# A change to a kernel

A Trainium2 kernel in raw Bass. Each change is traced through the code before it is run; then its result is given, and at the end why.

## The inputs

From the reference program:

~~~python
kernel_name = 'mk_xattn_seq_d2_seqx_r4_4d7997'
~~~

The reference program's inputs, by name, type and shape:

~~~text
x: float32 [64, 128, 256]
ctx_1024: float32 [64, 128, 256]
L0_xattn_ln_q_g: float32 [256]
L0_xattn_ln_q_b: float32 [256]
L0_xattn_ln_k_g: float32 [256]
L0_xattn_ln_k_b: float32 [256]
L0_xattn_ln_v_g: float32 [256]
L0_xattn_ln_v_b: float32 [256]
L0_xattn_Wq: float32 [16, 64, 256]
L0_xattn_Wk: float32 [16, 64, 256]
L0_xattn_Wv: float32 [16, 64, 256]
L0_xattn_fc_w: float32 [256, 1024]
L0_xattn_fc_b: float32 [256]
L0_xattn_rel_bias: float32 [1023]
L0_xattn_ln2_g: float32 [256]
L0_xattn_ln2_b: float32 [256]
L0_xattn_W1: float32 [1024, 256]
L0_xattn_b1: float32 [1024]
L0_xattn_W2: float32 [256, 1024]
L0_xattn_b2: float32 [256]
L1_xattn_Wq: float32 [256, 256]
L1_xattn_bq: float32 [256]
L1_xattn_Wk: float32 [256, 16]
L1_xattn_bk: float32 [16]
L1_xattn_Wv: float32 [256, 16]
L1_xattn_bv: float32 [16]
L1_xattn_Wo: float32 [256, 256]
L1_xattn_bo: float32 [256]
L1_xattn_Wg: float32 [512, 256]
L1_xattn_bg: float32 [256]
L1_xattn_rms_w: float32 [256]
~~~

## The kernel

This version passes the check below. Parts that the changes do not touch are left out, as marked.

~~~python
from contextlib import ExitStack
import numpy as np
import concourse.bass as bass
from concourse import mybir
F32 = mybir.dt.float32
F32R = mybir.dt.float32r
ALU = mybir.AluOpType
ACT = mybir.ActivationFunctionType
P = 128
HI, LO = 0, 1
BANKS, BANK = 8, 512
class Bank:
    tile, giver = None, None
    def __getitem__(self, key):
        return self.tile[key]
    def give(self, token):
        self.giver = token
class Step:
    def __init__(self, engine, name, value, by, work, after, place):
        self.engine, self.name, self.value, self.by, self.work = engine, name, value, by, work
        self.after, self.place = after, place
class Steps:
    ENGINES = ("sync", "tensor", "vector", "scalar", "gpsimd")
    TABLE = {"gelu": "gelu", "exps0": "exp", "exps1": "exp", "tanh": "exp"}
    LENGTH = dict(
        x_turned=0.43, c_turned=0.43, rawc_turned=0.43, h_turned=0.43, x2_turned=0.43, proj_qk=1.31, proj_v=1.31,
        proj_kv1=1.2, proj_q1=1.75, scores=1.0, scores1=0.45, probs0_turned=0.43, probs1_turned=0.43, pv=1.0,
        pv1=1.0, fc=1.35, w1=1.35, w2=1.45, out_mm=2.6, center=0.43,
score_max0=0.85, score_max1=0.85, neg_max0=0.08, neg_max1=0.08, sum_inv0=0.1, sum_inv1=0.1, k_out=0.8, v_out=0.6, probs0_out_v=0.6, probs1_out_v=0.6, o_lo=0.6, x_lo=0.6, c_lo=0.6, h_lo=0.6,
        hid_hi=0.6, hid_lo=1.15, o1_out=0.33, k1_out=0.25, ag=0.6, gate=0.15, x_hat=0.4, x1=0.6, x2=0.6,
        ln0_stats=0.6, ln2_stats=0.3, x_norm=0.33, c_norm=0.33, h_norm=0.33, kblock_lo=1.05, q1_lo=1.6,
# ... lines 32 to 38 stand in the diff
    ISSUE = 0.1
    def __init__(self, nc, ctx, tiles):
        self.nc, self.ctx, self.tiles = nc, ctx, tiles
        self.sem, self.count, self.engine_of = {}, {}, {}
        self.steps = []
        self.queue = {e: [] for e in self.ENGINES}
        self.place = 0.0
    def step(self, engine, name, work, after=(), by=1):
        if name not in self.sem:
            self.sem[name] = self.ctx.enter_context(self.nc.semaphore(name))
            self.count[name], self.engine_of[name] = 0, engine
        assert self.engine_of[name] == engine
        self.count[name] += by
        after = [token for token in after if token is not None]
        self.steps.append(Step(engine, name, self.count[name], by, work, after, self.place))
        return name, self.count[name]
    def order(self):
# ... lines 56 to 63 left out
        free = [(0.0, i, None) for i in range(len(self.tiles))]
# ... lines 65 to 78 left out
        while left:
# ... lines 80 to 100 left out
            for t in s.after:
                if not isinstance(t, Bank):
                    waits.append(t)
                elif t.tile is None:
# ... lines 105 to 107 left out
                    if last_reader is not None:
                        waits.append(last_reader)
            if token in freed_by:
                free.append((ends[token] + self.HANDOVER, freed_by[token].index, token))
            self.queue[s.engine].append((s, waits))
        self.clock = clock
    def load(self, name, work, after=()):
        return self.step("sync", name, work, after, by=16)
    def replay(self, engine, eng):
        passed = {}
        for s, waits in self.queue[engine]:
            for name, value in waits:
                if passed.get(name, 0) < value:
                    passed[name] = value
                    eng.wait_ge(self.sem[name], value)
            s.work(eng).then_inc(self.sem[s.name], s.by)
def two_block_xattn(nc, t):
    NBATCH, SEQ, D = t["x"].shape
    GROUP = 2
    NG = NBATCH // GROUP
    KD = D // P
    TOK = GROUP * SEQ
    F = t["wq_t"].shape[1]
    H0 = 16
    HS = F // H0
    NC_F = F // P
    QUAD = BANK // SEQ
    NQ = H0 // QUAD
    QC = QUAD * HS // P
    QW = QUAD * HS
    H1 = 16
    HD = D // H1
    HPC = P // HD
# ... lines 141 to 147 left out
    with ExitStack() as ctx:
        S = Steps(nc, ctx, [ctx.enter_context(nc.psum_tensor(f"bank{i}", [P, BANK], F32)) for i in range(BANKS)])
        step, load = S.step, S.load
        def sb(name, shape, dt=F32):
            return ctx.enter_context(nc.sbuf_tensor(name, shape, dt))
        wq = sb("wq", [P, 2, KD, F], F32R)
        wk = sb("wk", [P, 2, KD, F], F32R)
        wv = sb("wv", [P, 2, KD, F], F32R)
        wfc = sb("wfc", [P, 2, NC_F, D], F32R)
# ... lines 157 to 168 stand in the diff
        winb = sb("winb", [P, SEQ])
        block_of = sb("block_of", [P, HPC])
        head_of = sb("head_of", [P, QUAD])
        ones = sb("ones", [P, P])
        half_exp = sb("half_exp", [P, 4])
# ... lines 174 to 188 stand in the diff
        normed = sb("normed", [P, NT, D])
        stats = sb("stats", [P, 4, 6])
        moments = sb("moments", [P, 4, 2])
        rstd = sb("rstd", [P, 4])
        stats2 = sb("stats2", [P, GROUP, 6])
        moments2 = sb("moments2", [P, GROUP, 2])
        rstd2 = sb("rstd2", [P, GROUP])
        xT = sb("xT", [P, 2, KD, TOK], F32R)
        cT = sb("cT", [P, 2, KD, TOK], F32R)
        hT = sb("hT", [P, 2, KD, TOK], F32R)
        rawcT = sb("rawcT", [P, KD, TOK])
# ... lines 200 to 203 left out
        NS = 4
        soft = sb("soft", [P, NS, QUAD, SEQ])
        softT = sb("softT", [P, NS, QUAD, SEQ])
# ... lines 207 to 211 left out
        HH = NC_F // 2
        hid = sb("hid", [P, HH, TOK])
        hidS = sb("hidS", [P, 2, HH, TOK], F32R)
        x2T = sb("x2T", [P, KD, TOK])
        UW = QUAD * HD
# ... lines 217 to 229 left out
        sumsq = sb("sumsq", [P, 1])
        rrms = sb("rrms", [P, 1])
        def f32(ap):
            return ap.bitcast(F32)
        def mm3(pe, out, stat, mov, first, last, **kw):
# ... lines 235 to 263 stand in the diff
            pool.memset(ident[:], 0.0)
            pool.memset(center[:], -1.0 / SEQ)
            pool.memset(winb[:], 0.0)
            pool.memset(block_of[:], 1.0)
            return pool.memset(vpad[:], 0.0)
        filled = step("gpsimd", "filled", pool_consts)
        def pool_select(pool):
# ... lines 271 to 276 left out
            return pool.affine_select(out=block_of[:], in_=block_of[:], compare_op=ALU.is_ge, fill=0.0, base=0,
                                      pattern=[[-HD, HPC]], channel_multiplier=1)
        selected = step("gpsimd", "selected", pool_select, [filled])
        def pool_select2(pool):
            pool.affine_select(out=winb[:], in_=winb[:], compare_op=ALU.is_ge, fill=MASKED,
                               base=WINDOW_HALF, pattern=[[-1, SEQ]], channel_multiplier=1)
            return pool.affine_select(out=block_of[:], in_=block_of[:], compare_op=ALU.is_ge, fill=0.0,
                                      base=HD - 1, pattern=[[HD, HPC]], channel_multiplier=-1)
# ... lines 285 to 344 stand in the diff
        col_read = [None, None]
# ... lines 346 to 364 stand in the diff
                for k in range(KD):
                    last = pe.matmul(bank[:, 0:D], wo_t[:, k * D + i * P:k * D + (i + 1) * P],
                                     wga[:, k * D:(k + 1) * D], start=(k == 0), stop=(k == KD - 1))
                return last
            token = step("tensor", "bias_mm", wo_wg, got + [bank])
            done = step("vector", "bias", lambda v, i=i, bank=bank: v.tensor_copy(
                wog[:, i, D:2 * D], bank[:, 0:D]), [token])
            bank.give(done)
        bank = Bank()
        for k in range(KD):
            made = step("vector", "bcol_made", lambda v, k=k: v.tensor_scalar(
                bcol[:, k % 2, :], ones[:], bo_col[:, k:k + 1], None, ALU.mult), [col_read[k % 2], consts])
            token = step("tensor", "bias_mm", lambda pe, k=k, bank=bank: pe.matmul(
                bank[:, 0:D], bcol[:, k % 2, :], wga[:, k * D:(k + 1) * D], start=(k == 0), stop=(k == KD - 1)),
# ... lines 379 to 395 stand in the diff
                for i, src in enumerate(sources):
                    last = v.bn_stats(st[:, i, :], src)
                return last
            a = step("vector", f"{tag}_stats", bn, after)
            def aggregate(v):
# ... lines 401 to 430 left out
        def fetch(g):
            s = g % 2
            done["x", (g,)] = load(f"load_x{s}", lambda sp: sp.dma_start(
                X[:, s, :, :], t["x"][g * GROUP:(g + 1) * GROUP].rearrange("b t d -> t b d")), [of("x1", g - 2)])
            done["c", (g,)] = load("load_c", lambda sp: sp.dma_start(
                C[:], t["ctx"][g * GROUP:(g + 1) * GROUP].rearrange("b t d -> t b d")),
                [of("c_norm", g - 1), of("rawc_turned", g - 1)])
        def front_stats(g):
            s = g % 2
            done["ln", (g,)] = layernorm_stats(
                "ln0", [X[:, s, b, :] for b in range(GROUP)] + [C[:, b, :] for b in range(GROUP)],
                stats, moments, rstd, [of("x", g), of("c", g), of("x_norm", g - 1), of("c_norm", g - 1)])
        def front_norm(g, which):
            name = "xc"[which]
            pieces, tokens = [], []
            for b in range(GROUP):
                src = X[:, g % 2, b, :] if which == 0 else C[:, b, :]
                slot, token = normalise(name, src, moments, rstd, which * GROUP + b, [of("ln", g)])
                pieces.append(slot)
                tokens.append(token)
            done[name + "_norm", (g,)] = tokens[-1]
            state[name, g] = pieces
        def front_turn(g, which):
            name, dst = "xc"[which], (xT, cT)[which]
            pieces = state.pop((name, g))
            bank, turned = to_feature_major(name, [normed[:, s, :] for s in pieces], [of(name + "_norm", g)])
# ... lines 457 to 459 left out
            lo = split_out(name, bank, lambda part: dst[:, part, :, :].rearrange("p k n -> p (k n)"), turned, readers)
            done[name + "T", (g,)] = lo
        def turn_raw(g):
            bank, turned = to_feature_major("rawc", [C[:, b, :] for b in range(GROUP)], [of("c", g)])
            done["rawc_turned", (g,)] = turned
            done["raw", (g,)] = step("scalar", "rawc_copy", lambda a: a.copy(
                rawcT[:].rearrange("p k n -> p (k n)"), bank[:]),
                                     [turned, of("proj_kv1", g - 1)])
            bank.give(done["raw", (g,)])
        def proj_kv1(g):
# ... lines 470 to 482 stand in the diff
            done["v1", (g,)] = step("vector", "k1_out", lambda v: v.tensor_tensor(
                v1[:, g % NK1, :, :], bank[:, TOK:TOK + GROUP * HD].rearrange("p (b e) -> p b e", b=GROUP),
                bv1[:].unsqueeze(1).broadcast_to([P, GROUP, HD]), ALU.add), [of("vpad", g - NK1, GROUP - 1)])
            bank.give(done["v1", (g,)])
        def proj_qk(g, Q):
            s = Q % 2
            for w, src, dst, bias, name in ((wq, xT, qT, bq, "q"), (wk, cT, kT, bk, "k")):
                bank = Bank()
                def mms(pe, w=w, src=src, bank=bank):
                    for c in range(QC):
                        cols = slice((Q * QC + c) * P, (Q * QC + c + 1) * P)
                        for k in range(KD):
# ... lines 495 to 501 stand in the diff
                        for c in range(QC):
                            i = Q * QC + c
# ... lines 504 to 510 stand in the diff
                            i = Q * QC + c
# ... lines 512 to 518 stand in the diff
        def prev_quad(g, Q):
            n = g * NQ + Q - 2
            return n // NQ, n % NQ
        def last_unit(g, Q):
            return g, 2 * Q + 1
        def proj_v(g, Q):
            s = Q % 2
            bank = Bank()
            def mms(pe):
                for b in range(GROUP):
                    for k in range(KD):
# ... lines 530 to 536 stand in the diff
        def biased_max(bank, bias_tile, scale, scored, slot):
            def add_max(v):
                for h in range(QUAD):
# ... lines 540 to 546 stand in the diff
        def exponentials(key):
            slot, scale, m = state[key]
            def exps(a):
                for h in range(QUAD):
                    last = a.activation(soft[:, slot, h, :], soft[:, slot, h, :], ACT.Exp,
                                        bias=neg_max[:, slot, h:h + 1], scale=scale,
                                        accum_out=row_sum[:, slot, h:h + 1])
                return last
            state[key] = (slot, step("scalar", "exps" + key[0][1], exps, [m]))
        def divide(key):
            slot, e = state[key]
            r = step("vector", "sum_inv" + key[0][1], lambda v: v.reciprocal(inv_sum[:, slot, :], row_sum[:, slot, :]), [e])
            state[key] = (slot, step("gpsimd", "norm_" + key[0], lambda p: p.tensor_tensor(
                soft[:, slot, :, :], soft[:, slot, :, :],
                inv_sum[:, slot, :].unsqueeze(2).broadcast_to([P, QUAD, SEQ]), ALU.mult), [e, r]))
        def turn_probs(block, slot, normed_token, on_scalar):
            bank = Bank()
            def transposes(pe):
                for h in range(QUAD):
# ... lines 566 to 577 stand in the diff
        def tiles(m):
            return m // 2, m % 2 * HS, [(c, b) for c in range(QC) for b in range(GROUP)]
        def scores(g, m):
            Q, r, which = tiles(m)
            s = Q % 2
            bank = Bank()
            def mms(pe):
                for h, (c, b) in enumerate(which):
# ... lines 586 to 588 left out
            mm = done["scores", (g, m)] = step("tensor", "scores", mms, [of("q", g, Q), of("k", g, Q), bank])
# ... lines 590 to 594 left out
        def pv0(g, Q):
            s = Q % 2
            bank = Bank()
            units = [(slot, token, r) for slot, token, r in
                     (state.pop(("a0", g, m)) + (tiles(m)[1],) for m in (2 * Q, 2 * Q + 1))]
            def mms(pe):
                for h, (c, b) in enumerate(tiles(2 * Q)[2]):
                    col = (b * QC + c) * SEQ
                    for slot, _, r in units:
                        last = pe.matmul(bank[r:r + HS, col:col + SEQ], V[:, s, b, c * P + r:c * P + r + HS],
                                         softT[:, slot, h, :], start=True, stop=True)
# ... lines 606 to 612 stand in the diff
            if Q == 0:
                state["fc"] = Bank()
            bank = state["fc"]
            token = state["oT"]
            def mms(pe):
                for b in range(GROUP):
                    for c in range(QC):
                        last = mm3(pe, bank[:, b * D:(b + 1) * D], lambda part: OT[:, part, b, c, :],
# ... lines 621 to 627 stand in the diff
            bank = state["fc"]
            xb = step("gpsimd", "x_plus_fcb", lambda p: p.tensor_tensor(
                X[:, s, :, :], X[:, s, :, :], fcb[:].unsqueeze(1).broadcast_to([P, GROUP, D]), ALU.add),
# ... lines 631 to 637 stand in the diff
            for b in range(GROUP):
                slot, token = normalise("h", xs[:, b, :], moments2, rstd2, b, [rs])
                pieces.append(slot)
                tokens.append(token)
            done["x1b", (g,)] = step("gpsimd", "x1_plus_b2", lambda p: p.tensor_tensor(
                xs, xs, b2[:].unsqueeze(1).broadcast_to([P, GROUP, D]), ALU.add), [tokens[-1], consts])
            state["h", g] = (pieces, tokens)
        def turn_h(g):
            pieces, tokens = state.pop(("h", g))
            bank, turned = to_feature_major("h", [normed[:, s, :] for s in pieces], tokens)
            for s in pieces:
                scratch_free[s] = turned
            lo = split_out("h", bank, lambda part: hT[:, part, :, :].rearrange("p k n -> p (k n)"), turned, [of("w1", g - 1, 1)])
            done["hT", (g,)] = lo
        def mlp_in(g, half, pair):
            bank = Bank()
            first = half * HH + pair * 2
            def mms(pe):
                for c in range(2):
                    for k in range(KD):
                        last = mm3(pe, bank[:, c * TOK:(c + 1) * TOK],
# ... lines 659 to 671 stand in the diff
            flat = hid[:].rearrange("p c n -> p (c n)")
            act = step("scalar", "gelu", lambda a: a.activation(flat, flat, ACT.Gelu), [state["hid"]])
            hi = step("vector", "hid_hi", lambda v: v.tensor_copy(
                hidS[:, HI, :, :].rearrange("p c n -> p (c n)"), flat), [act, state.get("w2_read")])
            lo = step("vector", "hid_lo", lambda v: v.tensor_tensor(
                hidS[:, LO, :, :].rearrange("p c n -> p (c n)"), flat,
                f32(hidS[:, HI, :, :]).rearrange("p c n -> p (c n)"), ALU.subtract), [hi, act])
            state["hid_read"] = lo
            state["hidS"] = lo
        def mlp_out(g, half, b):
            if half == 0 and b == 0:
                state["w2"] = Bank()
            bank = state["w2"]
            def mms(pe):
                for c in range(HH):
                    last = mm3(pe, bank[:, b * D:(b + 1) * D], lambda part: hidS[:, part, c, b * SEQ:(b + 1) * SEQ],
# ... lines 688 to 694 stand in the diff
            x2 = done["x2", (g,)] = step("vector", "x2", lambda v: v.tensor_tensor(flat, bank[:], flat, ALU.add),
                                         [state["w2_read"], of("x1b", g)])
            bank.give(x2)
        def turn_x2(g):
            bank, turned = to_feature_major("x2", [x1[:, g % 2, b, :] for b in range(GROUP)], [of("x2", g)])
            token = done["x2T", (g,)] = step("scalar", "x2_out", lambda a: a.copy(
                x2T[:].rearrange("p k n -> p (k n)"), bank[:]),
                                             [turned, of("out_mm", g - 1, GROUP - 1)])
            bank.give(token)
        def proj_q1(g):
            bank = Bank()
            def mms(pe):
# ... lines 707 to 711 left out
            mm = step("tensor", "proj_q1", mms, [of("x2T", g), bank, consts])
# ... lines 713 to 747 left out
        def scores1(g, b, u):
# ... lines 749 to 753 left out
            mm = done["scores1", (g, b, u)] = step("tensor", "scores1", mms, [of("q1", g), of("kblock", g, b), bank])
# ... lines 755 to 759 left out
        def pv1(g, b, c):
            if c == 0:
                state["o1"] = Bank()
            bank = state["o1"]
            units = [(slot, token, i * UW) for i, (slot, token) in
                     enumerate(state.pop(("a1", g, b, 2 * c + i)) for i in range(2))]
            def mms(pe):
                for h in range(QUAD):
                    for slot, _, r in units:
                        last = pe.matmul(bank[r:r + UW, c * SEQ:(c + 1) * SEQ], vpad[:, h * UW:(h + 1) * UW],
                                         softT[:, slot, h, :], start=(h == 0), stop=(h == QUAD - 1))
                return last
# ... lines 772 to 778 stand in the diff
                    o1T[:].rearrange("p c n -> p (c n)"), bank[:, 0:KD * SEQ]), [mm, of("out_mm", pg, pb)])
                bank.give(token)
        def out_mm(g, b):
            bank = Bank()
            def mms(pe):
                pe.matmul(bank[:], o1T[:, 0, :], wog[:, 0, :], start=True, stop=False)
                for k in range(KD):
# ... lines 786 to 792 stand in the diff
            bank.give(a0)
            th = step("scalar", "tanh", lambda a: a.activation(gate[:], ag[:, D:2 * D], ACT.Tanh, scale=0.5),
                      [a0, of("mix1", pg, pb)])
            df = step("gpsimd", "mix", lambda p: p.tensor_tensor(ag[:, 0:D], ag[:, 0:D], x1[:, g % 2, b, :], ALU.subtract),
                      [a0, of("mix2", pg, pb)])
            g1 = step("vector", "gate", lambda v: v.tensor_scalar(gate[:], gate[:], 0.5, 0.5, ALU.mult, ALU.add), [th])
            g2 = step("gpsimd", "mix", lambda p: p.tensor_tensor(gate[:], gate[:], ag[:, D:2 * D], ALU.mult), [g1])
            m1 = done["mix1", (g, b)] = step("gpsimd", "mix", lambda p: p.tensor_tensor(
                ag[:, 0:D], ag[:, 0:D], gate[:], ALU.mult), [g2, df])
# ... lines 802 to 825 left out
        work = []
        def spread(start, span, pieces):
            work.extend((start + i * span / len(pieces), piece) for i, piece in enumerate(pieces))
# ... lines 829 to 874 left out
        def block1_pieces(g):
            pieces = [lambda: (spread_k(g, 0), spread_v(g, 0)), lambda: turn_x2(g), lambda: proj_q1(g)]
            units = [(b, u) for b in range(GROUP) for u in range(NU1)]
            for n in range(len(units) + 4):
# ... lines 879 to 884 left out
                if n % 2 == 1 and 0 <= n - 3 < len(units):
                    b, u = units[n - 3]
                    pieces.append(lambda b=b, u=u: pv1(g, b, u // 2))
                    if u // 2 == KD - 1 and b + 1 < GROUP:
                        pieces.append(lambda b=b: spread_v(g, b + 1))
                if 1 <= n and n - 1 < len(units):
                    b, u = units[n - 1]
                    pieces.append(lambda b=b, u=u: turn1(g, b, u))
                if 4 <= n and units[n - 4][1] == NU1 - 1:
# ... lines 894 to 900 stand in the diff
            spread(n, 1.0, attention_pieces(n))
        for g in range(NG):
            start = (g + 1) * UNITS + 3.0
            spread(start, MLP_SPAN, mlp_pieces(g))
            spread(start + MLP_SPAN, BLOCK1_SPAN, block1_pieces(g))
        for S.place, piece in sorted(work, key=lambda w: w[0]):
            piece()
        S.order()
        name, value = done["stored", (NBATCH - 1,)]
        fin = [(S.sem[name], value)]
        block = ctx.enter_context(nc.Block())
        @block.sync
        def _(eng):
            S.replay("sync", eng)
            for sem, value in fin:
                eng.wait_ge(sem, value)
        @block.tensor
        def _(eng):
            S.replay("tensor", eng)
        @block.vector
        def _(eng):
            S.replay("vector", eng)
        @block.scalar
        def _(eng):
            S.replay("scalar", eng)
        @block.gpsimd
        def _(eng):
            S.replay("gpsimd", eng)
def kernel(x, ctx_1024, **w):
    import concourse.bacc as bacc
    from concourse.bass_utils import run_bass_kernel_spmd
    D = x.shape[2]
    T = x.shape[1]
    a = {k.replace("L0_xattn_", "0").replace("L1_xattn_", "1"): v for k, v in w.items()}
    rel = a["0rel_bias"]
# ... lines 936 to 951 stand in the diff
    for name, v in arrays.items():
        v = np.ascontiguousarray(v)
        ins[f"in_{name}"] = v
        tensors[name] = nc.dram_tensor(f"in_{name}", v.shape, mybir.dt.from_np(v.dtype), kind="ExternalInput").ap()
    tensors["out"] = nc.dram_tensor("out_0", x.shape, F32, kind="ExternalOutput").ap()
# ... lines 957 to 959 left out
~~~

## The check

Each version is built for the chip and then run in the instruction-level simulator with its race detector on. The run must end, and the outputs must be finite and agree with the reference within bounds. A version can fail by a data race, a semaphore race, a deadlock, NaN or inf, wrong values, a read of memory that it has not written, or a refusal by the build. The simulator fills memory that was never written with NaN and refuses most reads of bytes that still belong to an earlier tile. The race detector takes semaphore waits and drains, with what follows from them, as order. Queue order serves between TensorE's matmuls and transposes, except in the row-tile case below; on another engine it does not order a compute instruction's write after an earlier compute instruction's read, whatever the distance. It also counts as data races, when nothing orders them, two engines on one PSUM bank and 32-partition quadrant, reads included; two matmuls from different row tiles of one tiling mode into one bank and quadrant; and two Pool instructions in which different Q7 cores both read or both write the same 16 partitions, the cores being counted from each operand's start partition. A wait on an engine's compute instruction covers its earlier compute instructions. Most reads of SBUF or PSUM bytes last written under another tensor's name are refused, padding included.

## Change 1, to the kernel above

~~~diff
--- before.py
+++ after.py
@@ -32,7 +32,7 @@
         exps0=1.7, exps1=1.7, q_out=0.72, probs0_out_s=0.48, probs1_out_s=0.48, o_hi=0.48, x_hi=0.48, c_hi=0.48, h_hi=0.48, hid_out=0.72, gelu=2.25,
         q1_out=1.43, x2_out=0.48, rawc_copy=0.48, tanh=0.31, square=0.4, y_out=0.26,
         norm_a0=1.0, norm_a1=1.0, kblock=1.0, vpad=0.33, mix=0.69, rrms=0.46, ln0_rstd=0.96, ln2_rstd=0.63,
-        x_plus_fcb=1.23, x1_plus_b2=1.23, load_x0=2.5, load_x1=2.5, load_c=2.5, store=2.5)
+        x_plus_fcb=1.23, x1_plus_b2=1.23, raw0=5.0, raw1=5.0, raw2=5.0, raw3=5.0, raw4=5.0, w_hi=1.0, w_lo=1.2, load_x0=2.5, load_x1=2.5, load_c=2.5, store=2.5)
     TABLE_LOAD = 1.3
     HANDOVER = 0.15
     PATIENCE = 0.1
@@ -157,12 +157,19 @@
         w1 = sb("w1", [P, 2, KD, F], F32R)
         w2 = sb("w2", [P, 2, NC_F, D], F32R)
         wq1 = sb("wq1", [P, KD, D])
-        wkv1 = sb("wkv1", [P, 2, KD, HD])
-        wk1 = sb("wk1", [P, KD, P])
+        wkv1 = sb("wkv1", [P, KD, P + HD])
         wog = sb("wog", [P, KD, 2 * D])
         wgx = sb("wgx", [P, KD, D])
-        gains = sb("gains", [P, 3 + 1, KD])
-        shifts = sb("shifts", [P, 3 + 1, KD])
+        NORMS = 4
+        cols = sb("cols", [P, t["cols"].shape[1]])
+        at = iter(np.cumsum([0] + 2 * NORMS * [KD] + [NC_F, KD, KD, 1]).tolist())
+        first = [next(at) for _ in range(2 * NORMS + 5)]
+        gains = [cols[:, first[i]:first[i + 1]] for i in range(NORMS)]
+        shifts = [cols[:, first[NORMS + i]:first[NORMS + i + 1]] for i in range(NORMS)]
+        b1, bq1, bo_col, bk1 = (cols[:, first[2 * NORMS + i]:first[2 * NORMS + i + 1]] for i in range(4))
+        rows = sb("rows", [P, 5 * D + HD])
+        fcb, b2, bog, rmsw, bv1 = (rows[:, i:j] for i, j in (
+            (0, D), (D, 2 * D), (2 * D, 4 * D), (4 * D, 5 * D), (5 * D, 5 * D + HD)))
         ident = sb("ident", [P, P])
         center = sb("center", [P, P])
         relb = sb("relb", [P, SEQ])
@@ -174,15 +181,6 @@
         bq = sb("bq", [P, NC_F])
         bk = sb("bk", [P, NC_F])
         bv = sb("bv", [P, NC_F])
-        b1 = sb("b1", [P, NC_F])
-        bq1 = sb("bq1", [P, KD])
-        bk1 = sb("bk1", [P, 1])
-        bo_col = sb("bo_col", [P, KD])
-        fcb = sb("fcb", [P, D])
-        b2 = sb("b2", [P, D])
-        bog = sb("bog", [P, 2 * D])
-        bv1 = sb("bv1", [P, HD])
-        rmsw = sb("rmsw", [P, D])
         X = sb("X", [P, 2, GROUP, D])
         C = sb("C", [P, GROUP, D])
         NT = 4
@@ -235,29 +233,18 @@
             pe.matmul(out, stat(LO), mov(HI), start=first, stop=False, **kw)
             pe.matmul(out, stat(HI), mov(LO), start=False, stop=False, **kw)
             return pe.matmul(out, stat(HI), mov(HI), start=False, stop=last, **kw)
-        def bcast(ap):
-            return ap.partition_broadcast(P)
-        small = []
-        for i, n in enumerate(("ln_q", "ln_k", "ln_v", "ln2")):
-            small.append((gains[:, i, :], t[n + "_g"]))
-            small.append((shifts[:, i, :], t[n + "_b"]))
-        small += [(relb[:], t["rel"]), (fcb[:], bcast(t["fc_b"])), (b2[:], bcast(t["b2"])),
-                  (b1[:], t["b1"]), (bq1[:], t["bq1"]), (bo_col[:], t["bo_col"]),
-                  (bog[:, 0:D], bcast(t["bo"])), (bog[:, D:2 * D], bcast(t["bg"])),
-                  (bv1[:], bcast(t["bv1"])), (rmsw[:], bcast(t["rms_w"])),
-                  (wq1[:], t["wq1"].rearrange("(k p) n -> p k n", p=P)),
-                  (wkv1[:, 0, :, :], t["wk1"].rearrange("(k p) n -> p k n", p=P)),
-                  (wkv1[:, 1, :, :], t["wv1"].rearrange("(k p) n -> p k n", p=P)),
-                  (wog[:, :, 0:D], t["wo"].rearrange("(k p) n -> p k n", p=P)),
-                  (wgx[:], t["wg"][D:2 * D, :].rearrange("(k p) n -> p k n", p=P))]
-        small += [(bk1[HD * j:HD * (j + 1), :], t["bk1"].rearrange("(p o) -> p o", o=1)) for j in range(HPC)]
-        def load_small(sp):
-            for dst, src in small[:-1]:
-                sp.dma_start(dst, src).then_inc(S.sem["consts"], 16)
-            return sp.dma_start(*small[-1])
-        S.sem["consts"] = ctx.enter_context(nc.semaphore("consts"))
-        S.count["consts"], S.engine_of["consts"] = 16 * (len(small) - 1), "sync"
-        consts = load("consts", load_small)
+        LOADS, SETUP = -90.0, -80.0
+        S.place = -100.0
+        cols_in = load("cols_in", lambda sp: sp.dma_start(cols[:], t["cols"]))
+        def by_chunk(ap):
+            return ap.rearrange("(k p) n -> p k n", p=P)
+        consts = None
+        for dst, src in ((relb[:], t["rel"]), (rows[:], t["rows"].partition_broadcast(P)),
+                         (wkv1[:], by_chunk(t["wkv1"])), (wq1[:], by_chunk(t["wq1"])),
+                         (wog[:, :, 0:D], by_chunk(t["wo"])), (wgx[:], by_chunk(t["wg"][D:2 * D, :]))):
+            S.place = LOADS + 1.0
+            consts = load("consts", lambda sp, dst=dst, src=src: sp.dma_start(dst, src))
+        S.place = SETUP
         def pool_consts(pool):
             pool.memset(half_exp[:], -0.5)
             pool.memset(ones[:], 1.0)
@@ -285,60 +272,63 @@
         masks = step("gpsimd", "selected", pool_select2, [selected])
         heads_made = step("gpsimd", "selected", lambda p: p.tensor_tensor(
             head_of[:], block_of[:, 0:QUAD], block_of[:, QUAD:2 * QUAD], ALU.add), [masks])
-        stage = [hid[:].rearrange("p a b -> p (a b)"), softT[:, 0:2, :, :].rearrange("p i j n -> p (i j n)")]
-        stage_free = [None, None]
-        HALF = KD * F // 2
-        bias_done = {}
-        def prepare(n, name, src, dst, gain, bias_cols):
-            slot = prepare.count % 2
-            prepare.count += 1
+        stage = [buf.rearrange("p i n -> p (i n)") for buf in (
+            soft[:, 0:2, :, :].rearrange("p s i n -> p (s i) n"), softT[:, 0:2, :, :].rearrange("p s i n -> p (s i) n"),
+            hid[:], softT[:, 2:4, :, :].rearrange("p s i n -> p (s i) n"),
+            soft[:, 2:4, :, :].rearrange("p s i n -> p (s i) n"))]
+        SOFT0, SOFTT0, HID, SOFTT1, SOFT1 = range(5)
+        stage_free, stage_used = [None] * 5, [None] * 5
+        bias_done, split = {}, {}
+        def prepare(name, slot, src, dst, gain=None, shift=None, out_bank=None, n=0):
             buf = stage[slot]
+            use, S.place = S.place, LOADS
             raw = load(f"raw{slot}", lambda sp: sp.dma_start(
                 buf if len(src.shape) == 2 else buf.rearrange("p (c n) -> p c n", c=src.shape[1]), src),
-                [stage_free[slot]])
-            used = None
-            if bias_cols is not None:
-                shift, out_bank = bias_cols
+                [stage_free[slot], stage_used[slot]])
+            used, S.place = None, use
+            if gain is None:
+                hi = step("scalar", "w_hi", lambda a: a.copy(dst(HI), buf), [raw])
+                lo = step("vector", "w_lo", lambda v: v.tensor_tensor(
+                    dst(LO), buf, f32(dst(HI)), ALU.subtract), [raw, hi])
+            else:
                 def bias_mm(pe):
                     for c in range(NC_F):
-                        last = pe.matmul(out_bank[:, c:c + 1], buf[:, c * P:(c + 1) * P], shifts[:, shift, n:n + 1],
+                        last = pe.matmul(out_bank[:, c:c + 1], buf[:, c * P:(c + 1) * P], shift,
                                          start=(n == 0 and c == 0), stop=(n == KD - 1), skip_group_check=True)
                     return last
-                used = step("tensor", "bias_mm", bias_mm, [raw, consts, out_bank])
-                bias_done[name] = used
-            ready = raw
-            if gain is not None:
-                ready = step("vector", "scaled", lambda v: v.tensor_scalar(
-                    buf, buf, gains[:, gain, n:n + 1], None, ALU.mult), [raw, consts, used])
-            hi = step("scalar", "w_hi", lambda a: a.copy(dst(HI), buf), [ready])
-            lo = step("vector", "w_lo", lambda v: v.tensor_tensor(dst(LO), buf, f32(dst(HI)), ALU.subtract),
-                      [ready, hi])
-            stage_free[slot] = lo
-            return lo
-        prepare.count = 0
-        def half_k(w):
-            return lambda n: (lambda part: w[:, part, n, :])
-        def half_c(w):
+                used = bias_done[name] = step("tensor", "bias_mm", bias_mm, [raw, cols_in, out_bank])
+                hi = step("scalar", "w_hi", lambda a: a.activation(
+                    dst(HI), buf, ACT.Identity, scale=gain), [raw, cols_in])
+                lo = step("vector", "w_lo", lambda v: v.scalar_tensor_tensor(
+                    dst(LO), buf, gain, f32(dst(HI)), ALU.mult, ALU.subtract), [raw, cols_in, hi])
+            stage_free[slot], stage_used[slot] = lo, used
+            split[name] = lo
+        def from_norm(name, i, w, src, bias, slots):
+            bank = Bank()
+            for n in range(KD):
+                prepare(name, slots[n], t[src][n * P:(n + 1) * P, :], lambda part, n=n: w[:, part, n, :],
+                        gains[i][:, n:n + 1], shifts[i][:, n:n + 1], bank, n)
+            if name == "w1":
+                made = step("vector", "bias", lambda v: v.tensor_tensor(
+                    bias[:], bank[:, 0:NC_F], bias[:], ALU.add), [bias_done[name], cols_in])
+            else:
+                made = step("vector", "bias", lambda v: v.tensor_copy(bias[:], bank[:, 0:NC_F]), [bias_done[name]])
+            bank.give(made)
+            bias_done[name] = made
+        def plain(name, w, src, slots):
             half = NC_F // 2
-            return lambda n: (lambda part: w[:, part, n * half:(n + 1) * half, :].rearrange("p c n -> p (c n)"))
-        for name, w, idx, src, bias in (("q", wq, 0, "wq_t", bq), ("k", wk, 1, "wk_t", bk), ("v", wv, 2, "wv_t", bv),
-                                        ("1", w1, 3, "w1_t", b1)):
-            bank = Bank()
-            for n in range(KD):
-                prepare(n, name, t[src][n * P:(n + 1) * P, :], half_k(w)(n), idx, (idx, bank))
-            if name == "1":
-                done = step("vector", "bias", lambda v, bank=bank: v.tensor_tensor(
-                    b1[:], bank[:, 0:NC_F], b1[:], ALU.add), [bias_done[name], consts])
-            else:
-                done = step("vector", "bias", lambda v, bank=bank, bias=bias: v.tensor_copy(
-                    bias[:], bank[:, 0:NC_F]), [bias_done[name]])
-            bank.give(done)
-            bias_done[name] = done
-        for w, src in ((wfc, "fc_t"), (w2, "w2_t")):
             for n in range(2):
-                rows = F // 2
-                weights = prepare(n, src, t[src][n * rows:(n + 1) * rows, :].rearrange("(c p) n -> p c n", p=P),
-                                  half_c(w)(n), None, None)
+                prepare(name, slots[n], t[src][n * half * P:(n + 1) * half * P, :].rearrange("(c p) n -> p c n", p=P),
+                        lambda part, n=n: w[:, part, n * half:(n + 1) * half, :].rearrange("p c n -> p (c n)"))
+        from_norm("wq", 0, wq, "wq_t", bq, (SOFT0, SOFTT0))
+        from_norm("wk", 1, wk, "wk_t", bk, (HID, SOFTT1))
+        from_norm("wv", 2, wv, "wv_t", bv, (SOFT1, SOFT0))
+        LOADS, S.place = LOADS + 2.0, 0.5
+        plain("wfc", wfc, "fc_t", (SOFTT0, HID))
+        S.place = 6.0
+        from_norm("w1", 3, w1, "w1_t", b1, (SOFTT1, SOFT1))
+        plain("w2", w2, "w2_t", (HID, SOFTT1))
+        S.place = 4.0
         bcol = x1[:, 0, :, 0:P]
         bank = Bank()
         token = None
@@ -346,19 +336,20 @@
         for c in range(NC_F):
             made = step("vector", "bcol_made", lambda v, c=c: v.tensor_scalar(
                 bcol[:, c % 2, :], ones[:], bv[:, c:c + 1], None, ALU.mult),
-                [filled, bias_done["v"], col_read[c % 2]])
+                [filled, bias_done["wv"], col_read[c % 2]])
             def fold(pe, c=c, bank=bank):
                 pe.matmul(bank[:, 0:D], bcol[:, c % 2, :], f32(wfc[:, HI, c, :]), start=(c == 0), stop=False)
                 return pe.matmul(bank[:, 0:D], bcol[:, c % 2, :], f32(wfc[:, LO, c, :]), start=False,
                                  stop=(c == NC_F - 1))
-            col_read[c % 2] = token = step("tensor", "bias_mm", fold, [made, weights, bank])
+            col_read[c % 2] = token = step("tensor", "bias_mm", fold, [made, split["wfc"], bank])
         fcb_ready = step("vector", "bias", lambda v, bank=bank: v.tensor_tensor(
             fcb[:], bank[:, 0:D], fcb[:], ALU.add), [token, consts])
         bank.give(fcb_ready)
-        wo_t, wga = stage[0][:, 0:KD * D], stage[1][:, 0:KD * D]
-        got = [load(f"raw{i}", lambda sp, dst=dst, src=src: sp.dma_start(
-            dst.rearrange("p (k n) -> p k n", k=KD), src.rearrange("(k p) n -> p k n", p=P)), [stage_free[i]])
-            for i, (dst, src) in enumerate(((wo_t, t["wo_t"]), (wga, t["wg"][0:D, :])))]
+        S.place = 7.0
+        wo_t, wga = stage[SOFT1][:, 0:KD * D], stage[SOFT1][:, KD * D:2 * KD * D]
+        got = [load(f"raw{SOFT1}", lambda sp, dst=dst, src=src: sp.dma_start(
+            dst.rearrange("p (k n) -> p k n", k=KD), by_chunk(src)), [stage_free[SOFT1], stage_used[SOFT1]])
+            for dst, src in ((wo_t, t["wo_t"]), (wga, t["wg"][0:D, :]))]
         for i in range(KD):
             bank = Bank()
             def wo_wg(pe, i=i, bank=bank):
@@ -379,17 +370,16 @@
                 [made, bank] + got)
         ready = step("vector", "bias", lambda v, bank=bank: v.tensor_tensor(
             bog[:, D:2 * D], bank[:, 0:D], bog[:, D:2 * D], ALU.add), [token, consts])
+        wog_ready = done
         bank.give(ready)
-        hid_free, softT_read = token, token
-        setup = step("vector", "bias", lambda v: v.tensor_copy(
-            wk1[:].rearrange("p k (j e) -> p k j e", j=HPC),
-            wkv1[:, 0, :, :].unsqueeze(2).broadcast_to([P, KD, HPC, HD])), [consts])
+        stage_free[SOFT1], stage_used[SOFT1] = token, None
         done = {}
         def of(stage, *index):
             return None if index[0] < 0 else done[stage, index]
         scratch_free = [None] * NT
         scratch_at = [0]
-        soft_free, softT_free = [None] * NS, [softT_read] * NS
+        soft_free = [[stage_free[i], stage_used[i]] for i in (SOFT0, SOFT0, SOFT1, SOFT1)]
+        softT_free = [[stage_free[i], stage_used[i]] for i in (SOFTT0, SOFTT0, SOFTT1, SOFTT1)]
         def layernorm_stats(tag, sources, st, mo, rs, after):
             n = len(sources)
             def bn(v):
@@ -470,13 +460,13 @@
             bank = Bank()
             def proj(pe):
                 for k in range(KD):
-                    pe.matmul(bank[:, 0:TOK], wk1[:, k, :], rawcT[:, k, :], start=(k == 0), stop=(k == KD - 1))
+                    pe.matmul(bank[:, 0:TOK], wkv1[:, k, 0:P], rawcT[:, k, :], start=(k == 0), stop=(k == KD - 1))
                 for b in range(GROUP):
                     for k in range(KD):
                         last = pe.matmul(bank[:, TOK + b * HD:TOK + (b + 1) * HD], rawcT[:, k, b * SEQ:(b + 1) * SEQ],
-                                         wkv1[:, 1, k, :], start=(k == 0), stop=(k == KD - 1))
-                return last
-            mm = done["proj_kv1", (g,)] = step("tensor", "proj_kv1", proj, [of("raw", g), bank, setup, consts])
+                                         wkv1[:, k, P:P + HD], start=(k == 0), stop=(k == KD - 1))
+                return last
+            mm = done["proj_kv1", (g,)] = step("tensor", "proj_kv1", proj, [of("raw", g), bank, consts])
             step("vector", "k1_out", lambda v: v.tensor_scalar(
                 k1T[:, g % NK1, :], bank[:, 0:TOK], bk1[:, 0:1], None, ALU.add),
                 [mm, of("kblock", g - NK1, GROUP - 1)])
@@ -495,7 +485,7 @@
                             last = mm3(pe, bank[:, c * TOK:(c + 1) * TOK], lambda part: w[:, part, k, cols],
                                        lambda part: src[:, part, k, :], k == 0, k == KD - 1)
                     return last
-                mm = step("tensor", "proj_qk", mms, [of("xT", g), of("cT", g), bank, weights])
+                mm = step("tensor", "proj_qk", mms, [of("xT", g), of("cT", g), bank, split["wq"], split["wk"]])
                 free = of("scores", *last_unit(*prev_quad(g, Q)))
                 if name == "q":
                     def out(a, bank=bank):
@@ -504,7 +494,7 @@
                             last = a.activation(qT[:, s, c, :], bank[:, c * TOK:(c + 1) * TOK], ACT.Identity,
                                                 bias=bq[:, i:i + 1])
                         return last
-                    token = step("scalar", "q_out", out, [mm, free, bias_done["q"]])
+                    token = step("scalar", "q_out", out, [mm, free, bias_done["wq"]])
                 else:
                     def out(v, bank=bank):
                         for c in range(QC):
@@ -512,7 +502,7 @@
                             last = v.tensor_scalar(kT[:, s, c, :], bank[:, c * TOK:(c + 1) * TOK], bk[:, i:i + 1],
                                                    None, ALU.add)
                         return last
-                    token = step("vector", "k_out", out, [mm, free])
+                    token = step("vector", "k_out", out, [mm, free, bias_done["wk"]])
                 bank.give(token)
                 done[name, (g, Q)] = token
             done["proj_qk", (g, Q)] = mm
@@ -530,7 +520,7 @@
                         last = mm3(pe, bank[:, b * QW:(b + 1) * QW], lambda part: cT[:, part, k, b * SEQ:(b + 1) * SEQ],
                                    lambda part: wv[:, part, k, Q * QW:(Q + 1) * QW], k == 0, k == KD - 1)
                 return last
-            mm = done["proj_v", (g, Q)] = step("tensor", "proj_v", mms, [of("cT", g), bank, weights])
+            mm = done["proj_v", (g, Q)] = step("tensor", "proj_v", mms, [of("cT", g), bank, split["wv"]])
             token = done["v", (g, Q)] = step("vector", "v_out", lambda v: v.tensor_copy(
                 V[:, s, :, :].rearrange("p b n -> p (b n)"), bank[:]), [mm, of("pv", *prev_quad(g, Q))])
             bank.give(token)
@@ -540,7 +530,7 @@
                     last = v.tensor_tensor_reduce(soft[:, slot, h, :], bank[:, h * SEQ:(h + 1) * SEQ], bias_tile[:],
                                                   1.0, LOWEST, ALU.add, ALU.max, row_max[:, slot, h:h + 1])
                 return last
-            m = step("vector", f"score_max{slot // 2}", add_max, [scored, soft_free[slot], consts, masks])
+            m = step("vector", f"score_max{slot // 2}", add_max, [scored, *soft_free[slot], consts, masks])
             bank.give(m)
             return step("vector", f"neg_max{slot // 2}", lambda v: v.tensor_scalar(
                 neg_max[:, slot, :], row_max[:, slot, :], -scale, None, ALU.mult), [m])
@@ -566,12 +556,12 @@
                     last = pe.transpose(bank[:, h * SEQ:(h + 1) * SEQ], soft[:, slot, h, :], ident[:])
                 return last
             turned = step("tensor", f"probs{block}_turned", transposes, [normed_token, bank])
-            soft_free[slot] = turned
+            soft_free[slot] = [turned]
             dst = softT[:, slot, :, :].rearrange("p h n -> p (h n)")
             if on_scalar:
-                token = step("scalar", f"probs{block}_out_s", lambda a: a.copy(dst, bank[:]), [turned, softT_free[slot]])
+                token = step("scalar", f"probs{block}_out_s", lambda a: a.copy(dst, bank[:]), [turned, *softT_free[slot]])
             else:
-                token = step("vector", f"probs{block}_out_v", lambda v: v.tensor_copy(dst, bank[:]), [turned, softT_free[slot]])
+                token = step("vector", f"probs{block}_out_v", lambda v: v.tensor_copy(dst, bank[:]), [turned, *softT_free[slot]])
             bank.give(token)
             return token
         state = {}
@@ -606,7 +596,7 @@
                 return last
             mm = done["pv", (g, Q)] = step("tensor", "pv", mms, [units[0][1], units[1][1], of("v", g, Q), bank])
             for slot, _, _ in units:
-                softT_free[slot] = mm
+                softT_free[slot] = [mm]
             dst = lambda part: OT[:, part, :, :, :].rearrange("p b c n -> p (b c n)")
             state["oT"] = split_out("o", bank, dst, mm, [state.get("fc_read")])
         def fc(g, Q):
@@ -621,7 +611,7 @@
                                    lambda part: wfc[:, part, Q * QC + c, :], Q == 0 and b == 0 and c == 0,
                                    Q == NQ - 1 and c == QC - 1, skip_group_check=True)
                 return last
-            state["fc_read"] = step("tensor", "fc", mms, [token, bank, weights])
+            state["fc_read"] = step("tensor", "fc", mms, [token, bank, split["wfc"]])
         def finish_attention(g):
             s = g % 2
             xs = x1[:, s, :, :]
@@ -631,7 +621,7 @@
                 [of("x", g), of("x_norm", g), fcb_ready])
             x1_done = done["x1", (g,)] = step("vector", "x1", lambda v: v.tensor_tensor(
                 xs.rearrange("p b d -> p (b d)"), bank[:], X[:, s, :, :].rearrange("p b d -> p (b d)"), ALU.add),
-                [state["fc_read"], xb, of("x1_read", g - 2)])
+                [state["fc_read"], xb, of("x1_read", g - 2), ready])
             bank.give(x1_done)
             rs = layernorm_stats("ln2", [xs[:, b, :] for b in range(GROUP)], stats2, moments2, rstd2, [x1_done])
             pieces, tokens = [], []
@@ -659,13 +649,13 @@
                                    lambda part: w1[:, part, k, (first + c) * P:(first + c + 1) * P],
                                    lambda part: hT[:, part, k, :], k == 0, k == KD - 1)
                 return last
-            mm = done["w1", (g, half)] = step("tensor", "w1", mms, [of("hT", g), bank, weights])
+            mm = done["w1", (g, half)] = step("tensor", "w1", mms, [of("hT", g), bank, split["w1"]])
             def out(a):
                 for c in range(2):
                     last = a.activation(hid[:, pair * 2 + c, :], bank[:, c * TOK:(c + 1) * TOK], ACT.Identity,
                                         bias=b1[:, first + c:first + c + 1])
                 return last
-            token = step("scalar", "hid_out", out, [mm, state.get("hid_read", hid_free), bias_done["1"]])
+            token = step("scalar", "hid_out", out, [mm, state.get("hid_read", stage_free[HID]), bias_done["w1"]])
             bank.give(token)
             state["hid"] = token
         def gelu(g, half):
@@ -688,7 +678,7 @@
                                lambda part: w2[:, part, half * HH + c, :], half == 0 and b == 0 and c == 0,
                                half == 1 and c == HH - 1, skip_group_check=True)
                 return last
-            state["w2_read"] = step("tensor", "w2", mms, [state["hidS"], bank, weights])
+            state["w2_read"] = step("tensor", "w2", mms, [state["hidS"], bank, split["w2"]])
         def block1_in(g):
             bank = state["w2"]
             flat = x1[:, g % 2, :, :].rearrange("p b d -> p (b d)")
@@ -772,7 +762,7 @@
             mm = done["pv1", (g, b, c)] = step("tensor", "pv1", mms,
                                                [units[0][1], units[1][1], of("vpad", g, b), bank])
             for slot, _, _ in units:
-                softT_free[slot] = mm
+                softT_free[slot] = [mm]
             if c == KD - 1:
                 pg, pb = before(g, b)
                 token = done["o1", (g, b)] = step("vector", "o1_out", lambda v: v.tensor_copy(
@@ -786,7 +776,7 @@
                     pe.matmul(bank[:, D:2 * D], x2T[:, k, b * SEQ:(b + 1) * SEQ], wgx[:, k, :],
                               start=False, stop=False, skip_group_check=True)
                 return pe.matmul(bank[:], o1T[:, 1, :], wog[:, 1, :], start=False, stop=True)
-            mm = done["out_mm", (g, b)] = step("tensor", "out_mm", mms, [of("o1", g, b), of("x2T", g), bank, setup])
+            mm = done["out_mm", (g, b)] = step("tensor", "out_mm", mms, [of("o1", g, b), of("x2T", g), bank, wog_ready, consts])
             pg, pb = before(g, b)
             a0 = step("vector", "ag", lambda v: v.tensor_tensor(ag[:], bank[:], bog[:], ALU.add),
                       [mm, of("mix1", pg, pb), ready])
@@ -894,7 +884,8 @@
                     b = units[n - 4][0]
                     pieces.append(lambda b=b: (out_mm(g, b), center_out(g, b)))
             return pieces
-        spread(-1.0, 1.0, [lambda: fetch(0), lambda: front_stats(0), lambda: front_norm(0, 0),
+        work.append((-95.0, lambda: fetch(0)))
+        spread(SETUP, 1.0, [lambda: front_stats(0), lambda: front_norm(0, 0),
                            lambda: front_norm(0, 1), lambda: front_turn(0, 0), lambda: front_turn(0, 1),
                            lambda: proj_qk(0, 0), lambda: proj_v(0, 0)])
         for n in range(NG * UNITS + 4):
@@ -936,16 +927,18 @@
     ntok = (rel.shape[0] + 1) // 2
     def columns(v):
         return v.reshape(-1, P).T
+    norms = ("0ln_q", "0ln_k", "0ln_v", "0ln2")
+    heads_in_chunk = P // a["1Wk"].shape[1]
     arrays = {
         "x": x, "ctx": ctx_1024,
         "wq_t": a["0Wq"].reshape(-1, D).T, "wk_t": a["0Wk"].reshape(-1, D).T, "wv_t": a["0Wv"].reshape(-1, D).T,
         "fc_t": a["0fc_w"].T, "w1_t": a["0W1"].T, "w2_t": a["0W2"].T,
-        "ln_q_g": columns(a["0ln_q_g"]), "ln_q_b": columns(a["0ln_q_b"]), "ln_k_g": columns(a["0ln_k_g"]), "ln_k_b": columns(a["0ln_k_b"]),
-        "ln_v_g": columns(a["0ln_v_g"]), "ln_v_b": columns(a["0ln_v_b"]), "ln2_g": columns(a["0ln2_g"]), "ln2_b": columns(a["0ln2_b"]),
-        "fc_b": a["0fc_b"], "b1": columns(a["0b1"]), "b2": a["0b2"],
         "rel": np.stack([rel[r + ntok - T:r + ntok][::-1] for r in range(T)]),
-        "wq1": a["1Wq"], "wk1": a["1Wk"], "wv1": a["1Wv"], "bq1": columns(a["1bq"]), "bk1": a["1bk"], "bv1": a["1bv"],
-        "wo": a["1Wo"], "wo_t": a["1Wo"].T, "bo": a["1bo"], "bo_col": columns(a["1bo"]), "wg": a["1Wg"], "bg": a["1bg"], "rms_w": a["1rms_w"],
+        "cols": np.concatenate([columns(a[n + "_g"]) for n in norms] + [columns(a[n + "_b"]) for n in norms] + [
+            columns(a["0b1"]), columns(a["1bq"]), columns(a["1bo"]), columns(np.tile(a["1bk"], heads_in_chunk))], axis=1),
+        "rows": np.concatenate([a["0fc_b"], a["0b2"], a["1bo"], a["1bg"], a["1rms_w"], a["1bv"]]),
+        "wkv1": np.concatenate([np.tile(a["1Wk"], (1, heads_in_chunk)), a["1Wv"]], axis=1),
+        "wq1": a["1Wq"], "wo": a["1Wo"], "wo_t": a["1Wo"].T, "wg": a["1Wg"],
     }
     nc = bacc.Bacc("TRN2", target_bir_lowering=False, num_devices=1)
     ins, tensors = {}, {}
~~~

### Trace

1. Hunks in order.
 - LENGTH gains raw0..raw4, w_hi, w_lo.
 - wkv1 becomes [P, KD, P+HD] and wk1 goes. gains, shifts, b1, bq1, bo_col, bk1 become slices of `cols`; fcb, b2, bog, rmsw, bv1 become slices of `rows`.
 - The small loads become `cols_in` (one DMA) and six `consts` loads.
 - Staging grows from two to five buffers over soft, softT and hid, with semaphores raw0..raw4. Places are set by hand.
 - wo_t and wga both move into SOFT1, and both loads go on `raw4`.
 - `setup` goes. soft_free and softT_free become lists. `weights` waits become `split[...]`.
 - Host arrays are packed to match.

2. Packing. The stage widths (hid HH*TOK, soft 2*QUAD*SEQ) agree with SEQ=128, D=256, F=1024, so KD=2 and NC_F=8. The cumsum over [0]+8*[2]+[8,2,2,1] has 13 entries, and `first` takes 2*4+5 = 13. Hence b1 is 16:24, bq1 24:26, bo_col 26:28, bk1 28:29. The host concatenates gains, shifts, b1, bq, bo and the tiled bk in that order: 29 columns. `rows` is fc_b, b2, bo, bg, rms_w, bv1, which gives 5*D+HD, and bog = 2D:4D holds bo then bg. wkv1 columns 0:P are Wk tiled P//HD times, which is what the removed broadcast copy built. These match.

3. Operands. `a.activation(dst(HI), buf, ACT.Identity, scale=gain)` takes a [P,1] pointer scale, which ScalarE accepts. `scalar_tensor_tensor(dst(LO), buf, gain, f32(dst(HI)), ALU.mult, ALU.subtract)` has SBUF inputs that all start at partition 0, so no quadrant mismatch arises. The value is buf*gain - HI, as before. buf is no longer scaled in place, so bias_mm and w_hi may both read it.

4. Does anything read `cols` before its load? bias_mm, w_hi and w_lo list cols_in. k1_out reads bk1 with only mm and kblock listed, and mm waits on consts, not cols_in. Vector, however, must run the wk/wq w_lo work (waiting on cols_in) before q and k exist, and a passed wait holds for later instructions; whether k1_out comes behind that work on the queue rests on the left-out lines of `order`.

5. Stage reuse: does each reload wait for all readers? The reload lists `[stage_free[slot], stage_used[slot]]`: lo (which waits on hi) and the bias matmul. Uses are SOFT0: wq0, wv1; SOFTT0: wq1, wfc0; HID: wk0, wfc1, w2_0; SOFTT1: wk1, w1_0, w2_1; SOFT1: wv0, w1_1, then wo_t and wga. `soft_free` takes lists for slots 0..3, and add_max waits on `*soft_free[slot]`; softT does likewise in turn_probs. hid_out waits on stage_free[HID], the w2_0 lo. Covered.

6. x1 doubles as bcol. The first x1 write could now overlap the setup, since setup runs at places 4 and 7. The x1 step gained `ready`, which follows the last bcol matmul. That closes it.

7. `consts`: six loads end at 16, 32, 48, 64, 80, 96. The variable holds the last token, so every wait asks for 96, the full total. No partial value is waited on, so sharing the semaphore is sound here.

8. raw4 counts: wv0 -> 16, w1_1 -> 32. The reload for w1_1 waits on wv0's lo, which waited on 16, so those increments never overlap. Next comes
 `got = [load(f"raw{SOFT1}", ...) for dst, src in ((wo_t, ...), (wga, ...))]`
 The first load's token is (raw4, 48), the second's (raw4, 64). Both have the same `after`, stage_free[SOFT1] and stage_used[SOFT1], and neither waits on the other. They are therefore in flight together on one semaphore.

9. Who waits, and at what value? wo_wg is stepped with `got + [bank]`. `order` does `waits.append(t)` per token, and `replay` runs in list order: passed is at most 32 on tensor, so `eng.wait_ge(raw4, 48)` is emitted, then `wait_ge(raw4, 64)`. Before the change these were raw0 and raw1, each with a single load of this pair.
 The wait at 48 can be met by wo_t's 16 increments, by wga's 16, or by a mix. The Trainium skill's page on DMA: Bandwidth & Descriptors warns that two DMAs in flight on one semaphore can satisfy an earlier threshold with the later transfer's completions, and that sync-queue completion is not FIFO. The later wait at 64 protects the data, since all 32 increments are needed there, so values stay right. The wait at 48 remains one that different increments can meet, which the check counts.

10. Could 48 be skipped? Only if tensor already held passed[raw4] >= 48. No earlier tensor step lists a token of these loads: wo_wg at i=0 is the first. The bcol matmuls and the i=1 step come later and emit nothing. The other printed loads do not share this trouble: cols_in is one load, load_x is split by s, and load_c's next load follows the old one's readers.

11. Names against places. w1's bias_mm (place 6.0) is counted before fold's bias_mm (place 4.0), and the w1 `bias` step before fcb_ready. Whether `order` keeps one name's steps in counted order lies in the left-out lines of `order`, so nothing is decided from it. Before the change, places also ran out of creation order (setup 0.0, prologue -1.0), but without a shared name.

12. Weighing. Data waits, shapes and operands hold up. The finding is the pair of unordered DMA loads on raw4 with an intermediate wait at 48 on the tensor queue. It does not depend on the schedule, because neither load ever waits on the other. Data races and wrong values are not expected from it, since the wait at 64 follows at once. The forecast is a semaphore race on raw4. The remaining doubt is whether the detector forgives two same-queue loads when the full count is awaited next.

Verdict before the run: it fails with a semaphore race (chance of passing: 27 in 100).

### Result

The version failed with a semaphore race.

~~~text
SemaphoreRace: PE (I-772) waits for semaphore $112 raw4 >= 48, which can be met by SP (I-92) (incremented it to 48) and also by SP (I-93) (incremented it to 64): on hardware the wait may pass after either.
~~~

## Trying a fix

Steps 8 to 10 found this: `SP (I-92)` is the `wo_t` load, reaching 48, and `SP (I-93)` the `wga` load, reaching 64. `PE (I-772)` needs no wait at 48; the total 64 alone covers both, as `consts` does with 96.

~~~diff
--- before.py
+++ after.py
@@ -350,5 +350,5 @@
         got = [load(f"raw{SOFT1}", lambda sp, dst=dst, src=src: sp.dma_start(
             dst.rearrange("p (k n) -> p k n", k=KD), by_chunk(src)), [stage_free[SOFT1], stage_used[SOFT1]])
-            for dst, src in ((wo_t, t["wo_t"]), (wga, t["wg"][0:D, :]))]
+            for dst, src in ((wo_t, t["wo_t"]), (wga, t["wg"][0:D, :]))][-1:]
         for i in range(KD):
             bank = Bank()
~~~

`got` keeps only the token (raw4, 64), so `wo_wg` and the `bcol` matmuls wait for all increments of both loads, and nothing asks for 48. Both loads still list the readers of SOFT1, so the earlier waits at 16 and 32 stay safe. Space and counts are unchanged. The risk is a second fault hidden behind the first, likely in the hand-set places or the left-out scheduling, or in a wait dropped with `weights` and `setup`. Chance of passing: 85 in 100.

The patched version passed the check.

The run confirms that the wait at 48 was the only fault that the check finds here; the patched version was not run on a chip. The wait that either transfer could meet is gone, and the wait for the total remains. The patch only quiets the check: by the printed code the matmuls waited for 64 before it too, so they still start only after both loads. Nothing is given up, since the two loads may still overlap. The risks named in the forecast did not show under this check, though the remark on the left-out scheduling was a guess.

## Why change 1 failed

For a wait for at least a count that a DMA's increments make up, an increment that it did not count is safe only when it is ordered after the wait or after the increments that the wait counted. The `wga` load is ordered after neither. The rule is the check's. Before the change, `load(f"raw{i}", ...)` gave the unordered pair separate semaphores.

On a chip this version would likely read nothing stale, because the wait at 64 follows the one at 48 before the matmuls run (code; not run). Only the checker objects.

The trace in hindsight. The forecast was right. Steps 8 and 9 decided it and hold; step 9 also saw that the wait at 64 protects the data. Step 4's remark that bq1 "on Scalar is covered the same way" rests on left-out lines, as does its account of the Vector queue order. Step 11 rightly left the same-name ordering open, since those lines of `order` are not printed; the failure message does not speak of it, and the patched version passed without touching it. Step 12's doubt, whether the wait at 48 on two same-queue loads is forgiven when the full count is awaited next, is settled: it is not.

To carry over. When loads that had separate semaphores are moved onto one, list every value waited on: if the loads can be in flight together, only the total after all of them is a safe wait, and an intermediate wait is reported even when the full one follows directly.
